# A change to a kernel

A Trainium2 kernel in raw Bass. Each change is traced through the code before it is run; then its result is given, and at the end why.

## The inputs

From the reference program:

~~~python
kernel_name = 'mk_conv_preact_d4_conv_nchw64_r2_ab813c'
~~~

The reference program's inputs, by name, type and shape:

~~~text
x: float32 [16, 32, 32, 32]
L0_conv_codebooks: float32 [8, 512, 32]
L1_conv_w_hidden: float32 [192, 32]
L1_conv_b_hidden: float32 [192]
L1_conv_w_dw: float32 [192, 3, 3]
L1_conv_b_dw: float32 [192]
L1_conv_w_proj: float32 [32, 64]
L1_conv_b_proj: float32 [32]
L1_conv_ln_w: float32 [64]
L1_conv_ln_b: float32 [64]
L2_conv_w_ud: float32 [32, 32, 9]
L2_conv_b_ud: float32 [32]
L2_conv_w_du: float32 [32, 32, 9]
L2_conv_b_du: float32 [32]
L2_conv_w_lr: float32 [32, 32, 9]
L2_conv_b_lr: float32 [32]
L2_conv_w_rl: float32 [32, 32, 9]
L2_conv_b_rl: float32 [32]
L3_conv_w_off: float32 [18, 32, 3, 3]
L3_conv_b_off: float32 [18]
L3_conv_g_gn_off: float32 [18]
L3_conv_b_gn_off: float32 [18]
L3_conv_w_dsc: float32 [32, 32, 9, 1]
L3_conv_b_dsc: float32 [32]
L3_conv_g_gn: float32 [32]
L3_conv_b_gn: float32 [32]
~~~

## The kernel

This version passes the check below. Parts that the changes do not touch are left out, as marked.

~~~python
from contextlib import ExitStack
import concourse.bass as bass
from concourse import mybir
F32 = mybir.dt.float32
BF16 = mybir.dt.bfloat16
F16 = mybir.dt.float16
U32 = mybir.dt.uint32
ALU = mybir.AluOpType
ACT = mybir.ActivationFunctionType
AX_X = mybir.AxisListType.X
P = 128
B, C, H, W = 16, 32, 32, 32
G = P // C
J = B // G
HW = H * W
BANK = 512
GN_EPS = 1e-5
START = 1
NC, K = 8, 512
KC = K // P
HALF = HW // 2
TT = HALF // P
TILES = TT * G
# ... lines 24 to 30 stand in the diff
        @block.sync
        def _(sp):
            for s in semaphores:
                sp.sem_inc(s, START)
def block_l0(nc, ps, X, io, const):
    ident, ident16, iota, eps = const["ident"], const["ident16"], const["iota"], const["eps"]
    minus_iota, one = const["minus_iota"], const["one"]
    with ExitStack() as ctx:
        def t(name, shape, dt=F32):
            return ctx.enter_context(nc.sbuf_tensor("l0_" + name, shape, dt))
# ... lines 41 to 48 left out
        mv = t("mv", [P, J, 2])
        std = t("std", [P, J])
        rstd = t("rstd", [P, J])
        ct_blk = t("ct_blk", [P, 2, G, K])
        csq = t("csq", [P, NC, K])
        csq_slot = t("csq_slot", [P, 2, K])
        cb = t("cb", [P, NC, KC, C])
        cb_left = t("cb_left", [P, NC, KC, C])
        cbp = t("cbp", [P, NC, PARTS, KC, C], BF16)
        cbp_slot = t("cbp_slot", [P, 2, PARTS, KC, C], BF16)
        scored = t("scored", [P, 4, K])
        top = t("top", [P, 2, TILES])
        idx8 = t("idx8", [P, 2, TILES, 8], U32)
        idx16 = t("idx16", [P, 2, TILES], F16)
# ... lines 63 to 69 stand in the diff
        s_csqp = sem("csqp")
        s_csq = sem("csq")
        s_cbp = sem("cbp")
        s_slot = [sem("slot_even"), sem("slot_odd")]
        s_gn = sem("gn")
        s_std = sem("std")
# ... lines 76 to 81 left out
        s_ib = sem("ib")
        s_away = sem("away")
        s_oh = {e: sem("oh_" + e) for e in sorted(set(ONEHOT))}
        s_pick = sem("pick")
        s_sum = sem("sum")
# ... lines 87 to 92 stand in the diff
        prime(nc, semaphores)
        block = ctx.enter_context(nc.Block())
        def halves(eng, body):
            def stage(j, s, par, use, which=(0, 1)):
                for h in which:
                    body(h, par, j * NC + s, j * (NC // 2) + use, s if isinstance(s, int) else None, j)
            def quarter(j):
                stage(j, 0, 0, 0, (1,))
                with eng.Fori(0, (NC - 2) // 2) as pair:
                    stage(j, pair * 2 + 1, 1, pair)
                    stage(j, pair * 2 + 2, 0, pair + 1)
                stage(j, NC - 1, 1, NC // 2 - 1)
            stage(0, 0, 0, 0, (0,))
            with eng.Fori(0, J - 1) as j:
                quarter(j)
                stage(j + 1, 0, 0, 0, (0,))
            quarter(J - 1)
# ... lines 110 to 116 stand in the diff
                    sp.dma_start(ct_blk[C * g:C * g + C, par, g, :], src).then_inc(s_slot[par], 16)
                sp.dma_start(csq_slot[:, par, :],
# ... lines 119 to 128 stand in the diff
                with sp.Fori(0, (NC - 2) // 2) as pair:
                    for u in range(2):
                        s = pair * 2 + (1 + u)
                        sp.wait_ge(s_pick, START + (j * NC + s) * (2 * G) + 1)
                        load(s + 1, u)
                if not last:
                    sp.wait_ge(s_pick, START + (j * NC + (NC - 1)) * (2 * G) + 1)
                    load(0, 0)
            with sp.Fori(0, J - 1) as j:
                quarter(j, False)
            quarter(J - 1, True)
            for par in range(2):
                sp.wait_ge(s_slot[par], START + 16 * LOADS * (J * NC // 2))
# ... lines 142 to 149 stand in the diff
            def scores(h, par, hs, tt):
                for g in range(G):
                    n = G * tt + g
                    if n >= G:
# ... lines 154 to 156 left out
                    at = HALF * h + P * tt
                    pe.matmul(ps[:, g, :], res[:, at:at + P], ct_blk[:, par, g, :],
                              start=True, stop=True).then_inc(s_score, 1)
            def spread(h, hs, g):
                if g == 0:
                    pe.wait_ge(s_idx, START + hs + 1)
                if g >= 2:
                    pe.wait_ge(s_ib, START + hs * G + (g - 1))
                for tt in range(TT):
                    mm = pe.matmul(ps[:, 4 + g % 2, P * tt:P * tt + P],
                                   idx16[:, h, G * tt + g:G * tt + g + 1].to_broadcast([P, P]), ident16[:],
                                   start=True, stop=True)
                mm.then_inc(s_ibp, 1)
            def pick(h, par, hs, g):
                for e in SHARE:
                    pe.wait_ge(s_oh[e], START + (hs * G + (g + 1)) * len(SHARE[e]))
                for a in range(PARTS):
                    for c in range(KC):
                        mm = pe.matmul(ps[C * g:C * g + C, 6 + h, :], cbp_slot[:, par, a, c, :],
                                       onehot[:, g, c, :], start=False, stop=True, skip_group_check=True)
                mm.then_inc(s_pick, 1)
            def half(h, par, st, use, s, j):
# ... lines 179 to 186 left out
                last, lh, lpar = hs - 1, 1 - h, par if h else 1 - par
# ... lines 188 to 192 left out
                spread(lh, last, 3)
                scores(h, par, hs, 2)
                if s == 0 and h == 1:
                    pe.wait_ge(s_sum, START + j * 2 + 2)
                    for i in range(2):
                        pe.matmul(ps[:, 6 + i, :], ident[:], xn[:, bass.ds(j * HW + i * HALF, HALF)],
                                  start=True, stop=True, skip_group_check=True)
                pick(lh, lpar, last, 0)
                pick(lh, lpar, last, 1)
                scores(h, par, hs, 3)
# ... lines 203 to 221 stand in the diff
                    act.wait_ge(s_ib, START + hs * G + (g + 1))
                    nc.scalar.activation(away[:, (g * len(mine) + i) % 2, :], ib16[:, g, :], ACT.Abs,
                                         bias=minus_iota[:, c:c + 1]).then_inc(s_away, 1)
                    act.wait_ge(s_away, START + n + 1)
                    nc.scalar.activation(onehot[:, g, c, :], away[:, (g * len(mine) + i) % 2, :], ACT.Relu,
                                         bias=one[:], scale=-1.0).then_inc(s_oh["act"], 1)
            def first_residual(h, j):
                nc.scalar.copy(res[:, HALF * h:HALF * (h + 1)],
                               xn[:, bass.ds(j * HW + h * HALF, HALF)]).then_inc(s_res, 1)
            def half(h, par, st, use, s, j):
                hs = st * 2 + h
                act.wait_ge(s_dve, START + hs * PER_HALF + 2 * PER_HALF)
                if s == NC - 1 and not isinstance(j, int):
                    first_residual(h, j + 1)
                nc.scalar.copy(idx16[:, h, :], idx8[:, h, :, 0]).then_inc(s_idx, 1)
                for g in range(G):
                    act.wait_ge(s_ibp, START + hs * G + (g + 1))
                    nc.scalar.copy(ib16[:, g, :], ps[:, 4 + g % 2, :]).then_inc(s_ib, 1)
                    if g >= 1:
                        onehot_act(hs, g - 1)
                onehot_act(hs, G - 1)
# ... lines 243 to 260 stand in the diff
                    for c in SHARE["pool"]:
                        nc.gpsimd.tensor_scalar(onehot[:, g, c, :], ib16[:, g, :], iota[:, c:c + 1], None,
                                                ALU.is_equal).then_inc(s_oh["pool"], 1)
            halves(pool, half)
        @block.vector
# ... lines 266 to 282 stand in the diff
                    scalar=LOWEST, op0=ALU.add, op1=ALU.max, accum_out=top[:, h, n:n + 1]).then_inc(s_dve, 1)
# ... lines 284 to 294 stand in the diff
                dve.wait_ge(s_out, START + j * 2 + (h + 1))
                nc.vector.tensor_tensor(picked[:], xn[:, at], ps[:, 6 + h, :], ALU.subtract).then_inc(s_sum, 1)
                dve.wait_ge(s_sum, START + j * 2 + (h + 3))
                nc.vector.tensor_tensor(X[:, at], X[:, at], picked[:], ALU.add).then_inc(s_out, 1)
            def half(h, par, st, use, s, j):
# ... lines 300 to 305 left out
                maximum(h, par, 0)
                for n in range(TILES - 1):
                    dve.wait_ge(s_score, START + hs * TILES + (n + 2))
                    dve.wait_ge(s_dve, START + hs * PER_HALF + (PER_HALF + max_count(n)))
# ... lines 310 to 317 stand in the diff
                if s == NC - 1 and h == 1:
                    finish(0, hs - 1, j)
                if s == 0 and h == 0 and not (isinstance(hs, int) and hs == 0):
                    finish(1, hs - 1, j - 1)
            dve.sem_inc(s_sum, 2)
            dve.sem_inc(s_out, 1)
            for j in range(J):
                for h in range(2):
                    at = j * HW + h * HALF
                    nc.vector.bn_stats(stats[:, j, h, :], X[:, at:at + HALF]).then_inc(s_gn, 1)
# ... lines 328 to 333 stand in the diff
            for j in range(J):
                at = slice(j * HW, (j + 1) * HW)
                nc.vector.tensor_scalar(xn[:, at], X[:, at], mv[:, j, 0:1], rstd[:, j:j + 1], ALU.subtract,
# ... lines 337 to 346 stand in the diff
TOKT = HW // P
HID = 6 * C
QC = 2 * C
PADW = W + 2
PADHW = PADW * (H + 2)
TAPROWS = 3 * C + 4
PIX = PATCH * PATCH
PRODS = 4 + 4 * (PIX - 4) // 2
LN_EPS = 1e-5
def block_l1(nc, ps, X, io, const):
    ident, eps = const["ident"], const["eps"]
    with ExitStack() as ctx:
        def t(name, shape, dt=F32):
            return ctx.enter_context(nc.sbuf_tensor("l1_" + name, shape, dt))
# ... lines 361 to 365 left out
        mv = t("mv", [P, J, 2])
        std = t("std", [P, J])
# ... lines 368 to 370 left out
        xi = t("xi", [TAPROWS, 3, G, HW])
        wh = t("wh", [TAPROWS, HID])
        wd = t("wd", [TAPROWS, 3, HID])
        wc = t("wc", [TAPROWS, 3, HID])
        fa = t("fa", [P, 2, PRODS])
        fb = t("fb", [P, 2, PRODS])
        fc = t("fc", [PRODS, PIX])
        lnw = t("lnw", [P, QC])
        lnb = t("lnb", [P, QC])
        wp = t("wp", [P, 2, C])
        bp = t("bp", [P, 1])
        qkv = t("qkv", [P, G, TOKT, HID])
        qf = t("qf", [PRODS, 2, BANK])
        prod = t("prod", [PRODS, 2, BANK])
# ... lines 385 to 392 left out
        yt = t("yt", [P, BANK])
        biased = t("biased", [P, 2, BANK])
        s_in = sem("in")
        s_border = sem("border")
        s_wc = sem("wc")
        s_gn = sem("gn")
        s_std = sem("std")
        s_xn = sem("xn")
        s_xta = sem("xta")
        s_xtd = sem("xtd")
        s_xi = [sem(f"xi{g}") for g in range(G)]
        s_conv = sem("conv")
        s_qkv = sem("qkv")
        s_dft = sem("dft")
        s_qf = sem("qf")
        s_prod = sem("prod")
        s_inv = sem("inv")
        s_ln = sem("ln")
        s_sq = sem("sq")
        s_pstd = sem("pstd")
        s_pool = sem("pool")
        s_tr = sem("tr")
        s_yt = sem("yt")
        s_proj = sem("proj")
        s_biased = sem("biased")
        s_out = sem("out")
        s_alone = sem("alone")
        LN_STEPS = 7
        ACT_TAPS = 9 - G
        def lay_tap(copy, n, j):
            kx, ky = divmod(n, 3)
            image = xpad[:, bass.ds(j, 1), ky:ky + H, kx:kx + W].rearrange("p j y x -> p (j y) x")
            src = image.rearrange("p (a r) (b c) -> p a b r c", r=PATCH, c=PATCH)
            return copy(xt[:, kx, ky, :].rearrange("p (a b r c) -> p a b r c", a=PAIRS, b=PAIRS, r=PATCH), src)
# ... lines 427 to 429 left out
        def _(sp):
# ... lines 431 to 437 left out
            def gather(j, after):
# ... lines 439 to 442 left out
                for g in range(G):
                    if after is not None:
                        sp.wait_ge(s_conv, START + after * (G * PAIRS) + PAIRS * (g + 1))
                    for kx in range(3):
                        sp.dma_start(xi[C * kx:C * kx + C, :, g, :],
                                     xt[C * g:C * g + C, kx, :, :]).then_inc(s_xi[g], 16)
            gather(0, None)
            with sp.Fori(0, J - 1) as j:
                gather(j + 1, j)
            for g in range(G):
                sp.wait_ge(s_xi[g], START + 16 * 3 * J)
        @block.tensor
# ... lines 455 to 522 stand in the diff
            nc.scalar.activation(std[:], mv[:, :, 1], ACT.Sqrt, bias=eps[:]).then_inc(s_std, 1)
            act.wait_ge(s_xn, START + 1)
# ... lines 525 to 551 stand in the diff
                        act.wait_ge(s_prod, START + j * (2 * G) + (max(0, 2 * g - 1 + h) if g else 0))
# ... lines 553 to 576 stand in the diff
            pool.sem_inc(s_pool, 3 * G)
            pool.wait_ge(s_in, START + 16 * (9 + G))
            with pool.Fori(0, J) as j:
                for g in range(G):
                    v = qkv[:, g, :, 2 * QC:3 * QC]
                    pool.wait_ge(s_ln, START + j * (G * LN_STEPS) + (g * LN_STEPS + 3))
                    nc.gpsimd.tensor_tensor(sq[:], cen[:], cen[:], ALU.mult).then_inc(s_pool, 1)
                    pool.wait_ge(s_ln, START + j * (G * LN_STEPS) + (g * LN_STEPS + 6))
                    nc.gpsimd.tensor_tensor(y[1][:], y[0][:], lnw[:, None, :].to_broadcast([P, TOKT, QC]),
                                            ALU.mult).then_inc(s_pool, 1)
# ... lines 587 to 590 left out
        def _(dve):
            for j in range(J):
                for h in range(2):
                    at = j * HW + h * HALF
# ... lines 595 to 602 left out
            for j in range(J):
                nc.vector.tensor_scalar(xpad[:, j, 1:H + 1, 1:W + 1],
                                        X[:, j * HW:(j + 1) * HW].rearrange("p (y x) -> p y x", x=W),
                                        mv[:, j, 0:1], rstd[:, j:j + 1], ALU.subtract, ALU.mult).then_inc(s_xn, 1)
                if j == 0:
                    dve.wait_ge(s_xn, START + 1)
                    for n in range(ACT_TAPS, 9):
                        lay_tap(nc.vector.tensor_copy, n, 0).then_inc(s_xtd, 1)
            dve.wait_ge(s_in, START + 16 * (9 + G))
# ... lines 612 to 618 stand in the diff
                        dve.wait_ge(s_qf, START + j * (2 * G) + (2 * g + h + 1))
                        nc.vector.tensor_tensor(prod[:, h, :], qf[:, h, :], ps[0:PRODS, 3 + 2 * h, :],
                                                ALU.mult).then_inc(s_prod, 1)
                    base = g * LN_STEPS
                    patches = ps[:, 4, :].rearrange("p (t c) -> p t c", c=QC)
                    dve.wait_ge(s_inv, START + j * G + (g + 1))
                    nc.vector.tensor_reduce(msum[:], patches, AX_X, ALU.add).then_inc(s_ln, 1)
                    dve.wait_ge(s_ln, START + j * (G * LN_STEPS) + (base + 1))
                    nc.vector.tensor_scalar(mean[:], msum[:], 1.0 / QC, None, ALU.mult).then_inc(s_ln, 1)
                    dve.wait_ge(s_ln, START + j * (G * LN_STEPS) + (base + 2))
# ... lines 629 to 632 left out
                    if not last and g < 2:
                        for i in range(G):
                            dve.wait_ge(s_xi[i], START + j * (16 * 3) + 16 * 3)
                        for n in range(ACT_TAPS + 2 * g, ACT_TAPS + 2 * g + 2):
                            lay_tap(nc.vector.tensor_copy, n, j + 1).then_inc(s_xtd, 1)
                    dve.wait_ge(s_pstd, START + j * G + (g + 1))
                    nc.vector.reciprocal(prstd[:], pstd[:]).then_inc(s_ln, 1)
                    dve.wait_ge(s_ln, START + j * (G * LN_STEPS) + (base + 5))
                    nc.vector.tensor_tensor(y[0][:], cen[:], prstd[:, :, None].to_broadcast([P, TOKT, QC]),
                                            ALU.mult).then_inc(s_ln, 1)
# ... lines 643 to 658 stand in the diff
PITCH = W + 2 * MARGIN
STEPS = H - 1
DIRS = 4
def block_l2(nc, ps, X, io, const):
    ident, eps = const["ident"], const["eps"]
    with ExitStack() as ctx:
        def t(name, shape, dt=F32):
            return ctx.enter_context(nc.sbuf_tensor("l2_" + name, shape, dt))
# ... lines 667 to 671 left out
        mv = t("mv", [P, J, 2])
        std = t("std", [P, J])
# ... lines 674 to 676 left out
        bias = t("bias", [P, DIRS])
        s_in = sem("in")
        s_border = sem("border")
        s_gn = sem("gn")
        s_std = sem("std")
# ... lines 682 to 684 left out
        s_out = sem("out")
# ... lines 686 to 712 left out
        def _(pe):
            pe.wait_ge(s_in, START + 32)
            pe.wait_ge(s_xn, START + J)
            def step(d, i, parity, n):
# ... lines 717 to 721 left out
                for k in range(TAPS):
                    mm = pe.matmul(z, wt[:, d, k, :], line(d, previous(d, i), k), start=False,
# ... lines 724 to 731 left out
        def _(dve):
            dve.sem_inc(s_line, 1)
            for j in range(J):
                for h in range(2):
                    at = j * HW + h * HALF
# ... lines 737 to 758 left out
            for j in range(J):
                xj = X[:, j * HW:(j + 1) * HW].rearrange("p (y x) -> p y x", x=W)
# ... lines 761 to 767 left out
POINTS = [k for d in range(1, MID + 1) for k in (MID - d, MID + d)]
ITEMS = [(k, m) for k in POINTS for m in range(abs(k - MID))]
# ... lines 770 to 782 left out
        both = n + 1 < len(ITEMS) and ITEMS[n + 1][0] == k
# ... lines 784 to 789 left out
def block_l3(nc, ps, X, io, const):
    eps = const["eps"]
    operands, used = l3_schedule()
    quads = [(n, n2) for _, n, n2 in operands if n2 is not None]
    with ExitStack() as ctx:
        def t(name, shape, dt=F32):
            return ctx.enter_context(nc.sbuf_tensor("l3_" + name, shape, dt))
# ... lines 797 to 802 left out
        std = t("std", [P, J])
# ... lines 804 to 814 left out
        mv = t("mv", [P, 2, 2])
# ... lines 816 to 823 left out
        s_in = sem("in")
        s_border = sem("border")
        s_gn = sem("gn")
        s_std = sem("std")
# ... lines 828 to 830 left out
        s_conv = sem("conv")
# ... lines 832 to 843 left out
        s_out = sem("out")
# ... lines 845 to 847 left out
        first = {k: next(n for n, it in enumerate(ITEMS) if it[0] == k) for k in POINTS}
# ... lines 849 to 884 left out
            def quarter(j, prev, last):
                def own_rows(k):
                    for h in range(2):
                        rows = xe[:, bass.ds(j, 1), MID + H // 2 * h:MID + H // 2 * (h + 1), k:k + W]
                        if k == 0:
                            pe.wait_ge(s_raw[1], START + j * 2 + h)
                        pe.matmul(ps[:, 6 + h, :].rearrange("p (y x) -> p y x", x=W), w_dsc[:, k, :],
                                  rows.rearrange("p j y x -> p (j y) x"),
                                  start=(k == 0), stop=False, skip_group_check=True)
                    if k in AHEAD:
                        running_sum(3 + AHEAD.index(k), j)
                    if prev is not None and k in AVERAGES:
                        group_average(1, prev, AVERAGES.index(k))
                running_sum(2, j)
                for k in range(OWN_FIRST):
                    own_rows(k)
                done = 3 + len(AHEAD)
                for q, (k, n, n2) in enumerate(operands):
                    if not last and q >= NO - 2:
                        c = q - (NO - 2)
                        pe.wait_ge(s_ramp, START + j * (2 * NI) + 2 * (NI if c == 1 else first[POINTS[-1]]))
                        running_sum(c, j + 1)
                    c = POINTS.index(k)
                    while done < min(c + 3, len(POINTS)):
                        running_sum(done, j)
                        done += 1
                    if n2 is None:
                        pe.wait_ge(s_sum, START + j * NI + (n + 1))
                    else:
                        pe.wait_ge(s_quad, START + j * NQ + (quads.index((n, n2)) + 1))
                    for h in range(2):
                        mm = pe.matmul(ps[:, 6 + h, :], w_dsc[:, k, :],
                                       isum[:, n % RING, HALF * h:HALF * (h + 1)],
                                       start=False, stop=(q == NO - 1), skip_group_check=True)
                    mm.then_inc(s_used, 1)
                    if OWN_FIRST + q < SNAKE:
                        own_rows(OWN_FIRST + q)
# ... lines 922 to 970 left out
            def quarter(j, prev):
                for n, (k, m) in enumerate(ITEMS):
                    c = POINTS.index(k)
                    act.wait_ge(s_cum, START + j * len(POINTS) + (c + 1))
                    for e, sign in enumerate((1.0, -1.0)):
                        act.wait_ge(s_term, START + j * (2 * NI) + max(0, 2 * n + e - 3))
                        b = 2 + 2 * (c % 2)
                        nc.scalar.activation(ramp[:, (2 * n + e) % 4, :],
                                             ps[:, b:b + 2, :].rearrange("p b f -> p (b f)"), ACT.Relu,
                                             bias=minus[:, m:m + 1], scale=sign).then_inc(s_ramp, 1)
                    if prev is not None:
                        if n == ACT_SLOTS[0]:
                            copy_raw(1, prev)
                        if n == ACT_SLOTS[1]:
                            group_std(1, prev)
                        if n == ACT_SLOTS[2]:
                            output(prev)
# ... lines 988 to 1072 left out
            def add_output(j):
                xj = X[:, bass.ds(j * HW, HW)]
                dve.wait_ge(s_y, START + j + 1)
                nc.vector.tensor_tensor(xj, xj, y[:], ALU.add).then_inc(s_out, 1)
            def quarter(j, prev):
                rows = down[:, bass.ds(j, 1)].rearrange("p j y x -> p (j y) x")
                def add_quad(i):
                    n, n2 = quads[i]
                    dve.wait_ge(s_sum, START + j * NI + (n2 + 1))
                    nc.vector.tensor_tensor(isum[:, n % RING, :], isum[:, n % RING, :],
                                            isum[:, n2 % RING, :], ALU.add).then_inc(s_quad, 1)
                added = 0
                for n, (k, m) in enumerate(ITEMS):
                    for e, at in enumerate((MID + m, MID - m - 1)):
                        q = 2 * n + e
                        dve.wait_ge(s_ramp, START + j * (2 * NI) + (q + 1))
                        dve.wait_ge(s_sum, START + j * NI + max(0, n - 1))
                        nc.vector.scalar_tensor_tensor(
                            out=term[:, q % 4, :].rearrange("p (y x) -> p y x", x=W),
                            in0=ramp[:, q % 4, :].rearrange("p (y x) -> p y x", x=W), scalar=1.0,
                            in1=rows[:, at:at + H, k:k + W], op0=ALU.min, op1=ALU.mult).then_inc(s_term, 1)
                    while added < NQ and quads[added][1] <= n - 2:
                        add_quad(added)
                        added += 1
                    if prev is not None and n in DVE_PARTS:
                        group_norm(1, prev, (DVE_PARTS.index(n),))
                    if prev is not None and n == ADD_SLOT:
                        add_output(prev)
                while added < NQ:
                    add_quad(added)
                    added += 1
# ... lines 1104 to 1109 left out
CONSTS = ["ident", "ident16", "iota", "eps", "neg_half", "minus_iota", "one"]
def dft_matrices(np):
    y, x = np.divmod(np.arange(PIX), PATCH)
    fa, fb, fc, seen = [], [], [], set()
    for v in range(PATCH):
        for u in range(PATCH):
# ... lines 1116 to 1121 left out
            if mirror == (v, u):
                fa, fb, fc = fa + [re], fb + [re], fc + [re / PIX]
# ... lines 1124 to 1127 left out
    fa, fb, fc = (np.array(m).astype(np.float32) for m in (fa, fb, fc))
# ... lines 1129 to 1133 left out
def lay_out(inputs, np):
# ... lines 1135 to 1160 left out
    wp = np.asarray(inputs["L1_conv_w_proj"]).T
# ... lines 1162 to 1193 left out
    at = np.arange(P)
# ... lines 1195 to 1197 left out
def build_program(nc, io, out):
    with ExitStack() as ctx:
        def t(name, shape, dt=F32):
            return ctx.enter_context(nc.sbuf_tensor(name, shape, dt))
        X = t("X", [P, J * HW])
        ps = ctx.enter_context(nc.psum_tensor("ps", [P, 8, BANK], F32))
        const = {name: t("c_" + name, list(io[name].shape), io[name].dtype) for name in CONSTS}
        s_load = ctx.enter_context(nc.semaphore("load"))
        s_store = ctx.enter_context(nc.semaphore("store"))
        with nc.Block() as block:
            @block.sync
            def _(sp):
                for g in range(G):
                    sp.dma_start(X[C * g:C * g + C, :].rearrange("c (j f) -> c j f", j=J),
                                 io["x"][J * g:J * g + J].rearrange("j c h w -> c j (h w)")).then_inc(s_load, 16)
                for name in CONSTS:
                    sp.dma_start(const[name][:], io[name]).then_inc(s_load, 16)
                sp.wait_ge(s_load, 16 * (G + len(CONSTS)))
        for layer in LAYERS:
            layer(nc, ps, X, io, const)
        with nc.Block() as block:
            @block.sync
            def _(sp):
                for g in range(G):
                    sp.dma_start(out[J * g:J * g + J].rearrange("j c h w -> c j (h w)"),
                                 X[C * g:C * g + C, :].rearrange("c (j f) -> c j f", j=J)).then_inc(s_store, 16)
                sp.wait_ge(s_store, 16 * G)
LAYERS = [block_l0, block_l1, block_l2, block_l3]
def kernel(**inputs):
    import numpy as np
    import concourse.bacc as bacc
    from concourse.bass_utils import run_bass_kernel_spmd
    arrays = lay_out(inputs, np)
    nc = bacc.Bacc("TRN2", target_bir_lowering=False, num_devices=1)
    io = {n: nc.dram_tensor("in_" + n, a.shape, mybir.dt.from_np(a.dtype), kind="ExternalInput").ap()
          for n, a in arrays.items()}
    out = nc.dram_tensor("out", (B, C, H, W), F32, kind="ExternalOutput").ap()
    build_program(nc, io, out)
    r = run_bass_kernel_spmd(nc, [{"in_" + n: a for n, a in arrays.items()}], core_ids=[0])
    return r.results[0]["out"]
~~~

## The check

Each version is built for the chip and then run in the instruction-level simulator with its race detector on. The run must end, and the outputs must be finite and agree with the reference within bounds. A version can fail by a data race, a semaphore race, a deadlock, NaN or inf, wrong values, a read of memory that it has not written, or a refusal by the build. The simulator fills memory that was never written with NaN and refuses most reads of bytes that still belong to an earlier tile. The race detector takes semaphore waits and drains, with what follows from them, as order. Queue order serves between TensorE's matmuls and transposes, except in the row-tile case below; on another engine it does not order a compute instruction's write after an earlier compute instruction's read, whatever the distance. It also counts as data races, when nothing orders them, two engines on one PSUM bank and 32-partition quadrant, reads included; two matmuls from different row tiles of one tiling mode into one bank and quadrant; and two Pool instructions in which different Q7 cores both read or both write the same 16 partitions, the cores being counted from each operand's start partition. A wait on an engine's compute instruction covers its earlier compute instructions. Most reads of SBUF or PSUM bytes last written under another tensor's name are refused, padding included.

## Change 1, to the kernel above

~~~diff
--- before.py
+++ after.py
@@ -24,7 +24,6 @@
 PARTS = 3
 LOADS = G + 2
 ONEHOT = ("pool", "pool", "act", "act")
-DVE_SLOTS = (4, 6, 9, 11)
 LOWEST = -3.0e38
 def prime(nc, semaphores):
     with nc.Block() as block:
@@ -63,7 +62,7 @@
         ib16 = t("ib16", [P, G, HALF], F16)
         away = t("away", [P, 2, HALF], F16)
         onehot = t("onehot", [P, G, KC, HALF], BF16)
-        ctsq = t("ctsq", [C, NC, K])
+        ctsq = t("ctsq", [P, NC, K])
         s_in = sem("in")
         s_zero = sem("zero")
         s_sq = sem("sq")
@@ -87,6 +86,7 @@
         s_out = sem("out")
         s_alone = sem("alone")
         PER_HALF = 2 * TILES
+        LAST = 2 * J * NC - 1
         SHARE = {e: [c for c in range(KC) if ONEHOT[c] == e] for e in sorted(set(ONEHOT))}
         def max_count(n):
             return max(1, 2 * n)
@@ -110,7 +110,7 @@
         @block.sync
         def _(sp):
             sp.dma_start(cb[:], io["codes"]).then_inc(s_in, 16)
-            sp.dma_start(ctsq[:], io["codes_t"].rearrange("s c k -> c s k")).then_inc(s_in, 16)
+            sp.dma_start(ctsq[0:C], io["codes_t"].rearrange("s c k -> c s k")).then_inc(s_in, 16)
             def load(s, par):
                 for g in range(G):
                     src = io["codes_t"][bass.ds(s, 1)].rearrange("s c k -> (s c) k")
@@ -119,10 +119,12 @@
                              csq[:, bass.ds(s, 1), :].rearrange("p s k -> p (s k)")).then_inc(s_slot[par], 16)
                 sp.dma_start(cbp_slot[:, par].rearrange("p a k c -> p (a k c)"),
                              cbp[:, bass.ds(s, 1)].rearrange("p s a k c -> p (s a k c)")).then_inc(s_slot[par], 16)
-            sp.wait_ge(s_zero, START + 2)
-            sp.wait_ge(s_csq, START + NC)
+            sp.wait_ge(s_zero, START + 3)
+            sp.wait_ge(s_csq, START + 1)
             sp.wait_ge(s_cbp, START + 6)
             load(0, 0)
+            sp.wait_ge(s_zero, START + 4)
+            sp.wait_ge(s_csq, START + NC)
             def quarter(j, last):
                 sp.wait_ge(s_pick, START + j * (2 * G * NC) + 1)
                 load(1, 1)
@@ -142,8 +144,9 @@
         @block.tensor
         def _(pe):
             pe.wait_ge(s_sq, START + 1)
+            pe.wait_ge(s_zero, START + 2)
             for s in range(NC):
-                pe.matmul(ps[:, s, :], const["neg_half"][0:C, :], ctsq[:, s, :],
+                pe.matmul(ps[:, s, :], const["neg_half"][:], ctsq[:, s, :],
                           start=True, stop=True).then_inc(s_csqp, 1)
             pe.wait_ge(s_csq, START + NC)
             pe.wait_ge(s_xn, START + J)
@@ -203,19 +206,22 @@
                 pick(lh, lpar, last, 2)
                 pick(lh, lpar, last, 3)
             halves(pe, half)
-            last = 2 * J * NC - 1
             for g in range(G):
-                spread(1, last, g)
+                spread(1, LAST, g)
             for g in range(G):
-                pick(1, 1, last, g)
+                pick(1, 1, LAST, g)
         @block.scalar
         def _(act):
+            act.wait_ge(s_gn, START + 3 * J)
+            nc.scalar.activation(std[:], mv[:, :, 1], ACT.Sqrt, bias=eps[:]).then_inc(s_std, 1)
             act.wait_ge(s_in, START + 32)
-            nc.scalar.activation(ctsq[:], ctsq[:], ACT.Square).then_inc(s_sq, 1)
+            nc.scalar.activation(ctsq[0:C], ctsq[0:C], ACT.Square).then_inc(s_sq, 1)
             for s in range(NC):
                 act.wait_ge(s_csqp, START + s + 1)
                 nc.scalar.copy(csq[:, s, :], ps[:, s, :]).then_inc(s_csq, 1)
             def onehot_act(hs, g):
+                if isinstance(hs, int) and hs == LAST:
+                    return
                 mine = SHARE["act"]
                 for i, c in enumerate(mine):
                     n = hs * (G * len(mine)) + (g * len(mine) + i)
@@ -243,18 +249,21 @@
                 if s != NC - 1:
                     act.wait_ge(s_pick, START + hs * G + (G + 1))
                     nc.scalar.copy(res[:, HALF * h:HALF * (h + 1)], ps[:, 6 + h, :]).then_inc(s_res, 1)
-            act.wait_ge(s_gn, START + 3 * J)
-            nc.scalar.activation(std[:], mv[:, :, 1], ACT.Sqrt, bias=eps[:]).then_inc(s_std, 1)
             act.wait_ge(s_xn, START + J)
             for h in range(2):
                 first_residual(h, 0)
             halves(act, half)
         @block.gpsimd
         def _(pool):
+            nc.gpsimd.memset(ctsq[C:2 * C], 0.0).then_inc(s_zero, 1)
+            nc.gpsimd.memset(ctsq[2 * C:P], 0.0).then_inc(s_zero, 1)
+            pool.wait_ge(s_zero, START + 2)
             nc.gpsimd.memset(ct_blk[:, 0], 0.0).then_inc(s_zero, 1)
             nc.gpsimd.memset(ct_blk[:, 1], 0.0).then_inc(s_zero, 1)
             def half(h, par, st, use, s, j):
                 hs = st * 2 + h
+                if isinstance(hs, int) and hs == LAST:
+                    return
                 for g in range(G):
                     pool.wait_ge(s_ib, START + hs * G + (g + 1))
                     pool.sem_inc(s_alone, 1)
@@ -266,17 +275,6 @@
         def _(dve):
             dve.sem_inc(s_dve, PER_HALF)
             dve.sem_inc(s_pick, 1)
-            dve.wait_ge(s_in, START + 32)
-            nc.vector.tensor_scalar(cbp[:, :, 0], cb[:], -1.0, None, ALU.mult).then_inc(s_cbp, 1)
-            dve.wait_ge(s_cbp, START + 1)
-            nc.vector.scalar_tensor_tensor(out=cb_left[:], in0=cb[:], scalar=-1.0, in1=cbp[:, :, 0],
-                                           op0=ALU.mult, op1=ALU.subtract).then_inc(s_cbp, 1)
-            dve.wait_ge(s_cbp, START + 2)
-            nc.vector.tensor_copy(cbp[:, :, 1], cb_left[:]).then_inc(s_cbp, 1)
-            dve.wait_ge(s_cbp, START + 3)
-            nc.vector.tensor_tensor(cb[:], cb_left[:], cbp[:, :, 1], ALU.subtract).then_inc(s_cbp, 1)
-            dve.wait_ge(s_cbp, START + 4)
-            nc.vector.tensor_copy(cbp[:, :, 2], cb[:]).then_inc(s_cbp, 2)
             def maximum(h, par, n):
                 nc.vector.tensor_tensor_reduce(
                     out=scored[:, n % 4, :], in0=ps[:, n % G, :], in1=csq_slot[:, par, :], scale=1.0,
@@ -284,11 +282,6 @@
             def index(h, n):
                 nc.vector.max_index(idx8[:, h, n, :], top[:, h, n:n + 1].to_broadcast([P, 8]),
                                     scored[:, n % 4, :]).then_inc(s_dve, 1)
-            def onehot_dve(hs, g):
-                dve.wait_ge(s_ib, START + hs * G + (g + 1))
-                for c in SHARE["dve"]:
-                    nc.vector.tensor_scalar(onehot[:, g, c, :], ib16[:, g, :], iota[:, c:c + 1], None,
-                                            ALU.is_equal).then_inc(s_oh["dve"], 1)
             def finish(h, last, j):
                 at = bass.ds(j * HW + h * HALF, HALF)
                 dve.wait_ge(s_pick, START + last * G + (G + 1))
@@ -310,8 +303,6 @@
                     dve.sem_inc(s_alone, 1)
                     maximum(h, par, n + 1)
                     index(h, n)
-                    if n in DVE_SLOTS and "dve" in SHARE and not (isinstance(hs, int) and hs == 0):
-                        onehot_dve(hs - 1, DVE_SLOTS.index(n))
                 dve.wait_ge(s_dve, START + hs * PER_HALF + (PER_HALF + max_count(TILES - 1)))
                 dve.sem_inc(s_alone, 1)
                 index(h, TILES - 1)
@@ -328,6 +319,17 @@
             dve.wait_ge(s_gn, START + 2 * J)
             for j in range(J):
                 nc.vector.bn_aggr(mv[:, j, :], stats[:, j]).then_inc(s_gn, 1)
+            dve.wait_ge(s_in, START + 32)
+            nc.vector.tensor_scalar(cbp[:, :, 0], cb[:], -1.0, None, ALU.mult).then_inc(s_cbp, 1)
+            dve.wait_ge(s_cbp, START + 1)
+            nc.vector.scalar_tensor_tensor(out=cb_left[:], in0=cb[:], scalar=-1.0, in1=cbp[:, :, 0],
+                                           op0=ALU.mult, op1=ALU.subtract).then_inc(s_cbp, 1)
+            dve.wait_ge(s_cbp, START + 2)
+            nc.vector.tensor_copy(cbp[:, :, 1], cb_left[:]).then_inc(s_cbp, 1)
+            dve.wait_ge(s_cbp, START + 3)
+            nc.vector.tensor_tensor(cb[:], cb_left[:], cbp[:, :, 1], ALU.subtract).then_inc(s_cbp, 1)
+            dve.wait_ge(s_cbp, START + 4)
+            nc.vector.tensor_copy(cbp[:, :, 2], cb[:]).then_inc(s_cbp, 2)
             dve.wait_ge(s_std, START + 1)
             nc.vector.reciprocal(rstd[:], std[:]).then_inc(s_gn, 1)
             dve.wait_ge(s_gn, START + 3 * J + 1)
@@ -337,10 +339,12 @@
                                         ALU.mult).then_inc(s_xn, 1)
             dve.wait_ge(s_xn, START + J)
             halves(dve, half)
-            if "dve" in SHARE:
-                for g in range(G):
-                    onehot_dve(2 * J * NC - 1, g)
-            finish(1, 2 * J * NC - 1, J - 1)
+            for g in range(G):
+                dve.wait_ge(s_ib, START + LAST * G + (g + 1))
+                for c in range(KC):
+                    nc.vector.tensor_scalar(onehot[:, g, c, :], ib16[:, g, :], iota[:, c:c + 1], None,
+                                            ALU.is_equal).then_inc(s_oh[ONEHOT[c]], 1)
+            finish(1, LAST, J - 1)
             dve.wait_ge(s_out, START + 2 * J + 1)
 PATCH = 8
 PAIRS = H // PATCH
@@ -455,68 +459,70 @@
         def _(pe):
             pe.wait_ge(s_wc, START + 1)
             pe.wait_ge(s_in, START + 16 * (9 + G))
-            def quarter(j, last):
-                def conv(g, j):
-                    pe.wait_ge(s_xi[g], START + j * (16 * 3) + 16 * 3)
-                    for py in range(PAIRS):
-                        if g == 0 and py < 2:
-                            pe.wait_ge(s_qkv, START + j * (G * PAIRS))
-                        else:
-                            pe.wait_ge(s_qkv, START + j * (G * PAIRS) + (g * PAIRS + py - 1))
-                        for u in range(2):
-                            for ky in range(3):
-                                at = P * (2 * py + u)
-                                mm = pe.matmul(ps[:, py % 2, HID * u:HID * (u + 1)],
-                                               xi[:, ky, g, at:at + P], wc[:, ky, :],
-                                               start=(ky == 0), stop=(ky == 2))
-                        mm.then_inc(s_conv, 1)
-                def dft(g):
-                    pe.wait_ge(s_qkv, START + j * (G * PAIRS) + (g + 1) * PAIRS)
-                    pe.wait_ge(s_prod, START + j * (2 * G) + 2 * g)
-                    for h in range(2):
-                        if h == 1:
-                            pe.wait_ge(s_ln, START + j * (G * LN_STEPS) + ((g - 1) * LN_STEPS + 3 if g else 0))
-                            pe.wait_ge(s_yt, START + j * G + max(0, g - 1))
-                        for m, at in ((fa, 0), (fb, QC)):
-                            pe.matmul(ps[0:PRODS, 2 + 2 * h + (at > 0), :], m[:, h, :],
-                                      qkv[:, g, :, at:at + QC], start=True, stop=True).then_inc(s_dft, 1)
-                def inverse(g):
-                    for h in range(2):
-                        pe.wait_ge(s_prod, START + j * (2 * G) + (2 * g + h + 1))
-                        mm = pe.matmul(ps[PIX * h:PIX * (h + 1), 4, :], fc[:], prod[:, h, :],
-                                       start=True, stop=True)
-                    mm.then_inc(s_inv, 1)
-                def project(g):
-                    pe.wait_ge(s_pool, START + j * (3 * G) + (3 * G) + (3 * g + 3))
-                    pe.wait_ge(s_prod, START + j * (2 * G) + 2 * min(g + 2, G))
-                    for py in range(PAIRS):
-                        mm = pe.transpose(ps[:, 5, P * py:P * (py + 1)],
-                                          y[3][:, 2 * py:2 * py + 2, :].rearrange("p t c -> p (t c)"), ident[:])
-                    mm.then_inc(s_tr, 1)
-                    pe.wait_ge(s_yt, START + j * G + (g + 1))
-                    if g == 0:
-                        pe.wait_ge(s_biased, START + j * 2)
+            def conv(g, j):
+                pe.wait_ge(s_xi[g], START + j * (16 * 3) + 16 * 3)
+                for py in range(PAIRS):
+                    if g == 0 and py < 2:
+                        pe.wait_ge(s_qkv, START + j * (G * PAIRS))
+                    else:
+                        pe.wait_ge(s_qkv, START + j * (G * PAIRS) + (g * PAIRS + py - 1))
                     for u in range(2):
-                        mm = pe.matmul(ps[C * g:C * g + C, 6 + u, :], wp[:, u, :], yt[:],
-                                       start=True, stop=True)
-                    mm.then_inc(s_proj, 1)
-                if isinstance(j, int) and j < 0:
-                    conv(0, 0)
-                    return
+                        for ky in range(3):
+                            at = P * (2 * py + u)
+                            mm = pe.matmul(ps[:, py % 2, HID * u:HID * (u + 1)],
+                                           xi[:, ky, g, at:at + P], wc[:, ky, :],
+                                           start=(ky == 0), stop=(ky == 2))
+                    mm.then_inc(s_conv, 1)
+            def dft(g, j, first):
+                pe.wait_ge(s_qkv, START + j * (G * PAIRS) + (g + 1) * PAIRS)
+                pe.wait_ge(s_prod, START + j * (2 * G) + 2 * g)
+                for h in range(2):
+                    if h == 1:
+                        if not first or g >= 1:
+                            pe.wait_ge(s_ln, START + j * (G * LN_STEPS) + ((g - 1) * LN_STEPS + 3))
+                            pe.wait_ge(s_yt, START + j * G + (g - 1))
+                    for m, at in ((fa, 0), (fb, QC)):
+                        pe.matmul(ps[0:PRODS, 2 + 2 * h + (at > 0), :], m[:, h, :],
+                                  qkv[:, g, :, at:at + QC], start=True, stop=True).then_inc(s_dft, 1)
+            def inverse(g, j):
+                pe.wait_ge(s_prod, START + j * (2 * G) + (2 * g + 2))
+                for h in range(2):
+                    mm = pe.matmul(ps[PIX * h:PIX * (h + 1), 4, :], fc[:], prod[:, h, :],
+                                   start=True, stop=True)
+                mm.then_inc(s_inv, 1)
+            def project(g, j, next_dft=True):
+                pe.wait_ge(s_pool, START + j * (3 * G) + (3 * G) + (3 * g + 3))
+                if next_dft:
+                    pe.wait_ge(s_prod, START + j * (2 * G) + 2 * (g + 2))
+                for py in range(PAIRS):
+                    mm = pe.transpose(ps[:, 5, P * py:P * (py + 1)],
+                                      y[3][:, 2 * py:2 * py + 2, :].rearrange("p t c -> p (t c)"), ident[:])
+                mm.then_inc(s_tr, 1)
+                pe.wait_ge(s_yt, START + j * G + (g + 1))
+                if g == 0:
+                    pe.wait_ge(s_biased, START + j * 2)
+                for u in range(2):
+                    mm = pe.matmul(ps[C * g:C * g + C, 6 + u, :], wp[:, u, :], yt[:],
+                                   start=True, stop=True)
+                mm.then_inc(s_proj, 1)
+            def quarter(j, prev, last):
                 for g in range(G):
-                    dft(g)
+                    dft(g, j, prev is None)
                     if g + 1 < G:
                         conv(g + 1, j)
+                    elif not last:
+                        conv(0, j + 1)
                     if g:
-                        project(g - 1)
-                    inverse(g)
-                if not last:
-                    conv(0, j + 1)
-                project(G - 1)
-            quarter(-1, False)
-            with pe.Fori(0, J - 1) as j:
-                quarter(j, False)
-            quarter(J - 1, True)
+                        project(g - 1, j)
+                    elif prev is not None:
+                        project(G - 1, prev)
+                    inverse(g, j)
+            conv(0, 0)
+            quarter(0, None, False)
+            with pe.Fori(0, J - 2) as prev:
+                quarter(prev + 1, prev, False)
+            quarter(J - 1, J - 2, True)
+            project(G - 1, J - 1, False)
         @block.scalar
         def _(act):
             act.wait_ge(s_gn, START + 3 * J)
@@ -525,27 +531,23 @@
             for n in range(ACT_TAPS):
                 lay_tap(nc.scalar.copy, n, 0).then_inc(s_xta, 1)
             act.wait_ge(s_xn, START + J)
-            def quarter(j, last):
-                def next_taps(which):
-                    if last:
-                        return
-                    for g in range(G):
-                        act.wait_ge(s_xi[g], START + j * (16 * 3) + 16 * 3)
-                    for n in which:
-                        lay_tap(nc.scalar.copy, n, j + 1).then_inc(s_xta, 1)
-                def copy_qkv(g, j):
-                    for py in range(PAIRS):
-                        act.wait_ge(s_conv, START + j * (G * PAIRS) + (g * PAIRS + py + 1))
-                        act.wait_ge(s_pool, START + j * (3 * G) + 3 * (g + 1))
-                        nc.scalar.copy(qkv[:, g, 2 * py:2 * py + 2, :].rearrange("p t c -> p (t c)"),
-                                       ps[:, py % 2, 0:2 * HID]).then_inc(s_qkv, 1)
-                def copy_yt(g):
-                    act.wait_ge(s_tr, START + j * G + (g + 1))
-                    act.wait_ge(s_proj, START + j * G + g)
-                    nc.scalar.copy(yt[:], ps[:, 5, :]).then_inc(s_yt, 1)
-                if isinstance(j, int) and j < 0:
-                    copy_qkv(0, 0)
-                    return
+            def copy_qkv(g, j):
+                for py in range(PAIRS):
+                    act.wait_ge(s_conv, START + j * (G * PAIRS) + (g * PAIRS + py + 1))
+                    act.wait_ge(s_pool, START + j * (3 * G) + 3 * (g + 1))
+                    nc.scalar.copy(qkv[:, g, 2 * py:2 * py + 2, :].rearrange("p t c -> p (t c)"),
+                                   ps[:, py % 2, 0:2 * HID]).then_inc(s_qkv, 1)
+            def copy_yt(g, j):
+                act.wait_ge(s_tr, START + j * G + (g + 1))
+                act.wait_ge(s_proj, START + j * G + g)
+                nc.scalar.copy(yt[:], ps[:, 5, :]).then_inc(s_yt, 1)
+            def add_bias(j):
+                act.wait_ge(s_proj, START + j * G + G)
+                act.wait_ge(s_out, START + j * PAIRS)
+                for u in range(2):
+                    nc.scalar.activation(biased[:, u, :], ps[:, 6 + u, :], ACT.Identity,
+                                         bias=bp[:]).then_inc(s_biased, 1)
+            def quarter(j, prev, last):
                 for g in range(G):
                     for h in range(2):
                         act.wait_ge(s_dft, START + j * (4 * G) + (4 * g + 2 * h + 1))
@@ -553,24 +555,29 @@
                         nc.scalar.copy(qf[:, h, :], ps[0:PRODS, 2 + 2 * h, :]).then_inc(s_qf, 1)
                     if g + 1 < G:
                         copy_qkv(g + 1, j)
+                    elif not last:
+                        copy_qkv(0, j + 1)
                     if g:
-                        copy_yt(g - 1)
-                    next_taps(range(3 * g, min(3 * g + 3, ACT_TAPS)))
+                        copy_yt(g - 1, j)
+                    elif prev is not None:
+                        copy_yt(G - 1, prev)
+                        add_bias(prev)
+                    if not last:
+                        if g == 0:
+                            for i in range(G):
+                                act.wait_ge(s_xi[i], START + j * (16 * 3) + 16 * 3)
+                        for n in range(3 * g, min(3 * g + 3, ACT_TAPS)):
+                            lay_tap(nc.scalar.copy, n, j + 1).then_inc(s_xta, 1)
                     act.wait_ge(s_ln, START + j * (G * LN_STEPS) + (g * LN_STEPS + 4))
                     nc.scalar.activation(pstd[:], vsum[:], ACT.Sqrt, bias=eps[:],
                                          scale=1.0 / QC).then_inc(s_pstd, 1)
-                if not last:
-                    copy_qkv(0, j + 1)
-                copy_yt(G - 1)
-                act.wait_ge(s_proj, START + j * G + G)
-                act.wait_ge(s_out, START + j * PAIRS)
-                for u in range(2):
-                    nc.scalar.activation(biased[:, u, :], ps[:, 6 + u, :], ACT.Identity,
-                                         bias=bp[:]).then_inc(s_biased, 1)
-            quarter(-1, False)
-            with act.Fori(0, J - 1) as j:
-                quarter(j, False)
-            quarter(J - 1, True)
+            copy_qkv(0, 0)
+            quarter(0, None, False)
+            with act.Fori(0, J - 2) as prev:
+                quarter(prev + 1, prev, False)
+            quarter(J - 1, J - 2, True)
+            copy_yt(G - 1, J - 1)
+            add_bias(J - 1)
         @block.gpsimd
         def _(pool):
             nc.gpsimd.memset(xpad[:], 0.0).then_inc(s_border, 1)
@@ -612,7 +619,15 @@
             nc.vector.tensor_tensor(wc[:], wd[:], wh[:, None, :].to_broadcast([TAPROWS, 3, HID]),
                                     ALU.mult).then_inc(s_wc, 1)
             dve.wait_ge(s_xn, START + J)
-            def quarter(j, last):
+            def add_output(j):
+                xj = X[:, bass.ds(j * HW, HW)].rearrange("p (a r b c) -> p b a r c", r=PATCH, b=PAIRS, c=PATCH)
+                for u in range(2):
+                    dve.wait_ge(s_biased, START + j * 2 + (u + 1))
+                    src = biased[:, u, :].rearrange("p (a x r c) -> p x a r c", x=2, r=PATCH, c=PATCH)
+                    for x in range(2):
+                        nc.vector.tensor_tensor(xj[:, 2 * u + x], xj[:, 2 * u + x], src[:, x],
+                                                ALU.add).then_inc(s_out, 1)
+            def quarter(j, prev, last):
                 for g in range(G):
                     for h in range(2):
                         dve.wait_ge(s_dft, START + j * (4 * G) + (4 * g + 2 * h + 2))
@@ -643,16 +658,13 @@
                     dve.wait_ge(s_pool, START + j * (3 * G) + (3 * G) + (3 * g + 2))
                     nc.vector.tensor_tensor(y[2][:], y[1][:], lnb[:, None, :].to_broadcast([P, TOKT, QC]),
                                             ALU.add).then_inc(s_ln, 1)
-                xj = X[:, bass.ds(j * HW, HW)].rearrange("p (a r b c) -> p b a r c", r=PATCH, b=PAIRS, c=PATCH)
-                for u in range(2):
-                    dve.wait_ge(s_biased, START + j * 2 + (u + 1))
-                    src = biased[:, u, :].rearrange("p (a x r c) -> p x a r c", x=2, r=PATCH, c=PATCH)
-                    for x in range(2):
-                        nc.vector.tensor_tensor(xj[:, 2 * u + x], xj[:, 2 * u + x], src[:, x],
-                                                ALU.add).then_inc(s_out, 1)
-            with dve.Fori(0, J - 1) as j:
-                quarter(j, False)
-            quarter(J - 1, True)
+                    if g == 0 and prev is not None:
+                        add_output(prev)
+            quarter(0, None, False)
+            with dve.Fori(0, J - 2) as prev:
+                quarter(prev + 1, prev, False)
+            quarter(J - 1, J - 2, True)
+            add_output(J - 1)
             dve.wait_ge(s_out, START + PAIRS * J)
 TAPS = 9
 MARGIN = TAPS // 2
~~~

### Trace

1. The diff in order.
 - `DVE_SLOTS` and `onehot_dve` go; `LAST = 2 * J * NC - 1` comes in.
 - `ctsq` grows from C to P partitions. DMA and Square use `ctsq[0:C]`, Pool zeroes the rest, and the csq matmuls contract over 128 rows.
 - `sp` waits on `s_zero` +3 and `s_csq` +1 before `load(0, 0)`, then +4 and +NC.
 - `std` moves to the head of ACT; the `cbp` chain moves behind `bn_aggr` on DVE.
 - For hs = LAST, ACT and Pool skip the one-hots, and DVE makes all of them, raising `s_oh[ONEHOT[c]]`.
 - block_l1: PE, ACT and DVE quarters take `prev`. `project(G-1)`, `copy_yt(G-1)`, `add_bias` and `add_output` of a quarter move into g = 0 of the next, and `conv(0, j+1)` moves into g = 3. Banks 0 to 7 are touched, with `s_qkv`, `s_prod`, `s_ln`, `s_yt`, `s_biased` and `s_out`.

2. `ctsq`. Who writes rows 32 to 127 before the matmul? `memset(ctsq[C:2 * C])` and `memset(ctsq[2 * C:P])` do, each +1 on `s_zero`; PE has `wait_ge(s_zero, START + 2)` beside `s_sq` +1. Rows 0 to 31 come from the DMA and Square. Zero rows add zero. The free size stays 8·512·4 = 16 KiB, and the Bass allocator already reserved it on every partition. `neg_half`'s shape is set in a left-out line; the old `[0:C, :]` slice fits a taller tensor, so nothing printed contradicts 128 rows.

3. Do the Pool memsets clash between cores? Counted from the start partition, the first uses cores 0 and 1 on rows 32 to 63, the second cores 0 to 3 on rows 64 to 127: no rows in common. The full-height `ct_blk` memset puts core 2 on rows 32 to 47, where core 0 wrote, and `pool.wait_ge(s_zero, START + 2)` stands between them. The two `ct_blk` memsets share one core mapping. This closes.

4. `load(0, 0)` needs `ct_blk[:, 0]` (third `s_zero` increment), `csq[:, 0]` (first `s_csq`) and `cbp` (1+1+1+1+2 = 6). All three are waited on. `load(1, 1)` comes after +4 and +NC. ACT writing `csq[:, 1]` during the DMA touches other bytes.

5. Could the start-up reorder cycle? ACT: `s_gn` 3J, from 8 `bn_stats` and 4 `bn_aggr` (J = 4), then `std`, then Square. DVE: `bn_aggr`, `s_in` 32, the `cbp` chain with its four waits intact, then `s_std`. `s_std` needs only `s_gn`. No cycle.

6. The LAST one-hots. LAST = 63. The skip tests `isinstance(hs, int)`: `quarter(J - 1)` ends with `stage(3, 7, 1, 3)`, giving st = 31, h = 1, hs = 63, an int. Looped calls carry expressions and are smaller. So just hs 63 is skipped on ACT and Pool.

7. Two engines now raise `s_oh["pool"]` and two raise `s_oh["act"]`. Can DVE's increments precede those of hs 62? PE's `pick(62, 3)` waits for (62·4+4)·2 = 504 on both. Only afterwards comes `spread(1, LAST, 0)`, which leads to `s_ibp`, the ACT copy, `s_ib` 63·4+1 and DVE's wait. So every old increment has landed first. DVE adds 2 per g on each; `pick(LAST, g)` wants 504 + 2(g+1), matching. The same chain puts PE's reads of `onehot` for hs 62 ahead of DVE's writes, as the Trainium skill's TensorE page has matmuls start and complete in program order.

8. Is the tail free of deadlock? Spread g = 2 waits on `s_ib` 63·4+1, and ACT's copies do not depend on the one-hots. PE issues four spreads, then the picks. DVE reaches its loop after `finish(0, 62, 3)`, whose picks are in PE's half 63. The operands match Pool's form and DVE may read and write them. Closed.

9. l1 trips: `quarter(0, None)`, then prev = 0, 1 giving j = 1, 2, then `quarter(3, 2, True)`, then the tail `project(3, 3, False)`, `copy_yt`, `add_bias` and `add_output(3)`. All four quarters are covered.

10. Bank 4. `dft(0, j)` now waits for `s_ln` 28j − 4, where it waited for 28j. Is the bank free? 28(j−1)+21+3 is step 3 of g = 3; Pool's `cen*cen` waits on base + 3, so `cen` is finished then and later steps work from `cen`. `inverse` waits on both `prod`s, each following the `qf` copy of its bank.

11. Bank 5. `dft(g)` waits for `s_yt` 4j + g − 1. The last projection before it is number 4j + g − 1: at g = 0 it is project(2, j−1), at g = 1 project(3, j−1). `project(3, prev)` waits for `s_prod` 8prev + 10 = 8j + 2, which is the drain of `dft(0, j)`. The last call drops that wait; `inverse(3, 3)` already held PE to the full 32.

12. Banks 6 and 7. `project(0, j)` waits for `s_biased` 2j, the reads of `add_bias(j−1)`. `add_bias(prev)` waits for `s_proj` 4prev + 4 and `s_out` 4prev, and so finds `biased` drained. The totals at the end agree: `s_out` 16, `s_biased` 8.

13. Does `conv(0, j+1)` in g = 3 block PE for ever? It wants `s_qkv` 16(j+1), already required by `dft(3)`, and `s_xi[0]` 48(j+2). That gather needs taps laid by ACT and DVE in g = 0 and 1; their needs (`project(0)`, `inverse(0)`, `inverse(1)`) precede on PE. For py = 2, 3 ACT's `copy_qkv(0, j+1)` follows the `qf` copies of g = 3, which need `prod(3, 0)` at most. `qkv[:, 0]` was read by `dft(0, j)` before this conv, and the copy waits for Pool's 12(j+1)+3.

14. g = 0 with prev. PE: dft, conv(1), project(3, prev), inverse(0). ACT: qf, copy_qkv(1), copy_yt(3, prev), add_bias. DVE: prods, LN after `s_inv`, `add_output(prev)`. Each wait points at an item earlier in another queue. Does `y[3]` survive? Its next Pool write follows `inverse(0, j)`, which sits after the transposes on PE. The `xt` overwrite is still covered: the `s_xi` waits at g = 0 precede ACT's taps at g = 1.

15. Weighing: no count is off and no order is missing in the printed lines. The riskiest new access is DVE's writes to `onehot` with shared `s_oh`; `pick`'s `pe.wait_ge(s_oh[e], ...)` for hs 62, ahead of `spread(1, LAST, g)`, closes it. What remains open is `neg_half`'s unseen shape. The forecast is a pass.

Verdict before the run: it passes the check (chance of passing: 87 in 100).

### Result

The version passed the check.

## Why change 1 passed

A near version failed with a data race:

~~~text
RaceCondition: Serialization hazard (Pool instruction with Q7 core 0 writing SBUF partitions 32-47 then Pool instruction with Q7 core 2 writing SBUF partitions 32-47): the earlier instruction is Pool instruction #5 and engine Pool is only synchronized with Pool instructions through #4 when the current instruction issues; two Q7 cores both reading, or both writing, the same 16 SBUF partitions at the same time can corrupt data and hang the Pool engine (seen on trn2 hardware). Make the Pool engine wait for the earlier instruction's completion before it issues the current one.
Earlier instruction:
[cut]
~~~

From that version to this one:

~~~diff
--- before.py
+++ after.py
@@ -258,4 +258,5 @@
             nc.gpsimd.memset(ctsq[C:2 * C], 0.0).then_inc(s_zero, 1)
             nc.gpsimd.memset(ctsq[2 * C:P], 0.0).then_inc(s_zero, 1)
+            pool.wait_ge(s_zero, START + 2)
             nc.gpsimd.memset(ct_blk[:, 0], 0.0).then_inc(s_zero, 1)
             nc.gpsimd.memset(ct_blk[:, 1], 0.0).then_inc(s_zero, 1)
@@ -1234,5 +1235,5 @@
                                  X[C * g:C * g + C, :].rearrange("c (j f) -> c j f", j=J)).then_inc(s_store, 16)
                 sp.wait_ge(s_store, 16 * G)
-LAYERS = [block_l0]
+LAYERS = [block_l0, block_l1, block_l2, block_l3]
 def kernel(**inputs):
     import numpy as np
~~~

The place where this version could most easily break is on Pool. Until now the printed block_l0 code started every Pool operand at partition 0, so each 16-partition group stayed with one Q7 core. The new `nc.gpsimd.memset(ctsq[C:2 * C], 0.0)` starts at partition 32, so core 0 writes 32-47. The following `nc.gpsimd.memset(ct_blk[:, 0], 0.0)` starts at 0, so core 2 writes 32-47.

The bytes differ. The rule, given by the message and the check, concerns two cores writing the same 16 partitions with no completion wait between. The GPSIMD page adds that consecutive Pool instructions are no barrier between the cores.

`pool.wait_ge(s_zero, START + 2)` keeps it right: both `ctsq` memsets have raised `s_zero` before any full-height memset issues. The near version lacked that line, and its message names core 0 then core 2 writing 32-47, with Pool synchronized only through #4. The earlier instruction, #5, is likely the first `ctsq` memset, the one printed in block_l0 that puts core 0 there; the later is likely the `ct_blk[:, 0]` memset.

That run had `LAYERS = [block_l0]`, so it shows nothing about block_l1. There the moved work holds by its waits, such as `s_prod` 8j + 2 before `project(3, prev)` writes bank 5. A wait-free build was not run on a chip.

The trace in hindsight. The forecast was right. Step 3 decided it: it found core 0 and core 2 on rows 32 to 47 and named the wait between them. Step 15 ranked the `onehot` writes as riskiest, while the near run broke at the memsets of step 3.

Recounted: `s_oh` 504 for hs 62, `s_ln` 28j − 4, `s_yt` 4j + g − 1, `s_out` 16 and `s_biased` 8. The bound in step 13 is loose: the `qf` copies of g = 3 need `s_prod` 8j + 6, met by prod(2, 1).

Step 2's open doubt, the shape of `neg_half`, is settled by the pass. Steps 10 and 14 leaned on left-out lines for the `cen` and `y[3]` writes.

To carry over. When a change adds a Pool instruction whose operand starts at a partition other than 0, count the Q7 cores from that start and look for a completion wait or an explicit drain before the next Pool instruction in which a different core reads or writes the same 16 partitions, both reading or both writing, even if the tensors differ.
